# A change to a kernel

A Trainium2 kernel in raw Bass. Each change is traced through the code before it is run; then its result is given, and at the end why.

## The inputs

From the reference program:

~~~python
kernel_name = 'mk_gnn_resnorm_d1_gnn_r8_608c05'
~~~

The reference program's inputs, by name, type and shape:

~~~text
x: float32 [6250, 256]
src: int32 [200000]
dst: int32 [200000]
L0_gnn_W_gc: float32 [256, 256]
L0_gnn_b_gc: float32 [256]
L0_gnn_W_res: float32 [256, 256]
L0_gnn_b_res: float32 [256]
L0_gnn_Wg: float32 [256, 64]
L0_gnn_bg: float32 [64]
L0_gnn_w1: float32 [64, 256, 512]
L0_gnn_b1: float32 [64, 512]
L0_gnn_w2: float32 [64, 512, 256]
L0_gnn_b2: float32 [64, 256]
L0_gnn_gamma: float32 [256]
L0_gnn_beta: float32 [256]
~~~

## The kernel

This version passes the check below. Parts that the changes do not touch are left out, as marked.

~~~python
import concourse.bass as bass
from concourse import mybir
from contextlib import ExitStack
F32 = mybir.dt.float32
BF16 = mybir.dt.bfloat16
I32 = mybir.dt.int32
U32 = mybir.dt.uint32
I16 = mybir.dt.int16
ALU = mybir.AluOpType
ACT = mybir.ActivationFunctionType
AX = mybir.AxisListType
P = 128
N, D, EDGES = 6250, 256, 200000
H, EX, TOPK, CAP = 512, 64, 2, 1024
BN_EPS = LN_EPS = 1e-5
NT = -(-N // P)
LAST = N - (NT - 1) * P
NPAD = NT * P
EB = -(-EDGES // (P * P))
EFULL = EDGES // P
ETAIL = EDGES - EFULL * P
CPG = 8
COLS = EB * P
GCOLS = COLS // CPG
RING = 6
HOTS = 2
STEPS = -(-(-(-EDGES // P)) // (CPG * RING))
GROUPS = STEPS * RING
HB = 16
HQ = 4
HSTEPS = -(-(-(-EDGES // P)) // (HQ * HB))
SLOTCH = CAP // P
SC = EX * SLOTCH
MAIN = 3
TG = 7
NB = NT // TG
PAD_SRC = NPAD - 1
PAD_DST = 50 * P
UNUSED = 1.0e6
POOL_SCALES = tuple(range(2, NB))
DVE_NORMS = 4
DK, HK = D // P, H // P
def graph_moe_kernel(nc, x, src, dst, W_gc, b_gc, W_res, b_res, Wg, bg, w1, b1, w2, b2, gamma, beta, out):
    ctx = ExitStack()
    with ctx:
        def sb(name, shape, dt=F32):
            return ctx.enter_context(nc.sbuf_tensor(name, shape, dt))
        def sem(name):
            return ctx.enter_context(nc.semaphore(name))
        table = nc.dram_tensor("table", (NPAD, D), F32, kind="Internal").ap()
        nodes = nc.dram_tensor("nodes", (NPAD, D), F32, kind="Internal").ap()
        y2 = nc.dram_tensor("y2", (TOPK * NPAD, D), F32, kind="Internal").ap()
# ... lines 53 to 59 left out
        iota_b = sb("iota_b", [P, P], BF16)
        iota_s = sb("iota_s", [P, SC], I16)
        zeros = sb("zeros", [P, 2 * D])
        wgc = sb("wgc", [P, DK, D])
# ... lines 64 to 75 left out
        high0 = RING // 2 * CPG * (D + 1)
        stage = sb("stage", [P, high0 + CPG * P])
        ring_low = sb("ring", [P, RING // 2, CPG, D + 1])
        ring_high = stage[:, 0:high0].rearrange("p (q j r) -> p q j r", q=RING // 2, j=CPG)
        ring_idx = sb("ring_idx", [P, RING, CPG], I32)
        hot_low = sb("hot", [P, CPG, P])
        hot = (hot_low[:, :, :], stage[:, high0:high0 + CPG * P].rearrange("p (j d) -> p j d", j=CPG))
        slots = sb("slots", [P, 2, SC], I32)
        hotx = slots[:, :, :].rearrange("p a s -> p (a s)").bitcast(F32).rearrange("p (j d) -> p j d", j=CPG)
        dstx = sb("dstx", [P, CPG])
# ... lines 86 to 94 left out
        rs = sb("rs", [P, NT])
        tmp = sb("tmp", [P, NT])
        mS = sb("mS", [P, D])
        xS = sb("xS", [P, D])
        tS = sb("tS", [P, 4, P])
        yS = sb("yS", [P, D])
        ytS = sb("ytS", [P, DK, P])
        lg = sb("lg", [P, EX])
        v8 = sb("v8", [P, 8])
        i8 = sb("i8", [P, 8], U32)
        i8f = sb("i8f", [P, TOPK])
        pick = sb("pick", [P, TOPK, EX], BF16)
        picked = sb("picked", [P, EX], BF16)
        taken = sb("taken", [P, EX], BF16)
        tri = sb("tri", [P, P], BF16)
        ones_b = sb("ones_b", [P, P], BF16)
        junk = sb("junk", [P, TOPK, EX], BF16)
        rk = sb("rk", [P, TOPK])
        rki = sb("rki", [P, 3, TOPK], I32)
        rkf = sb("rkf", [P, 2, TOPK])
        qs = sb("qs", [P, TOPK])
        inval = sb("inval", [P, NT])
        hnum = sb("hnum", [P, TOPK, NT])
        sel = sb("sel", [P, TOPK, SC], BF16)
        lo1 = sb("lo1", [P, TOPK, 2, P], BF16)
        top = sb("top", [P, NT, TOPK])
        rank = sb("rank", [P, NT, TOPK])
        gate = sb("gate", [P, NT, TOPK])
        tok_f = stage[:, 0:SC]
        tok_t = stage[:, SC:2 * SC]
        gidx, sidx = slots[:, 0, :], slots[:, 1, :]
        nch_f = sb("nch_f", [1, EX])
        nch_i = sb("nch_i", [1, EX], I32)
        b1r = sel[0:EX, :, :].rearrange("p k s -> p (k s)").bitcast(F32)
        b1T = sb("b1T", [P, HK, EX])
        b1e = sb("b1e", [P, HK])
        w1s = stage[:, 0:2 * DK * H].rearrange("p (b k h) -> p b k h", b=2, k=DK)
        w2s = stage[:, 2 * DK * H:4 * DK * H].rearrange("p (b j d) -> p b j d", b=2, j=HK)
        b2s = stage[:, 4 * DK * H:4 * DK * H + 2 * D].rearrange("p (b d) -> p b d", b=2)
        ybuf = stage[:, 0:4 * TG * D].rearrange("p (b k t d) -> p b k t d", b=2, k=TOPK, t=TG)
        sq = stage[:, 0:2 * TG * D].rearrange("p (b t d) -> p b t d", b=2, t=TG)
        arena = ring_low[:, :, :, :].rearrange("p a b c -> p (a b c)")
        taken_to = [0]
        def piece(n):
            taken_to[0] += n
            return arena[:, taken_to[0] - n:taken_to[0]]
        xg = piece(2 * MAIN * D).rearrange("p (b k d) -> p b k d", b=2, k=MAIN)
        xgT = piece(MAIN * D).rearrange("p (k c r) -> p k c r", k=MAIN, c=DK)
        h1 = piece(MAIN * H).rearrange("p (k j r) -> p k j r", k=MAIN, j=HK)
        outs = piece(2 * MAIN * D).rearrange("p (b k d) -> p b k d", b=2, k=MAIN)
        xgx = piece(D)
        xgTx = piece(D).rearrange("p (c r) -> p c r", c=DK)
        late = hot_low[:, :, :].rearrange("p a b -> p (a b)")
        gb = late[:, 0:2 * D].rearrange("p (a d) -> p a d", a=2)
        h1x = late[:, 2 * D:2 * D + H].rearrange("p (j r) -> p j r", j=HK)
        outx = mS
        mean, var, vroot, scale = xS, yS, tS[:, 0:DK, :].rearrange("p c r -> p (c r)"), tS[:, DK:2 * DK, :].rearrange("p c r -> p (c r)")
        slot_idx = sb("slot_idx", [P, 2, 2, MAIN], I32)
# ... lines 153 to 155 left out
        banks = [ctx.enter_context(nc.psum_tensor(f"bank{i}", [P, 512], F32)) for i in range(8)]
        lo_hot = stage[:, 0:HQ * HB * P // 2].bitcast(BF16).rearrange("p (b c n) -> p b c n", b=HQ, c=HB)
        hi0 = HQ * HB * P // 2
        hi_hot = stage[:, hi0:hi0 + HQ * HB * NT // 2].bitcast(BF16).rearrange("p (b c t) -> p b c t", b=HQ, c=HB)
        s0 = 2 * TG * D
        SFX = 656
        sfx = stage[0:1, s0:s0 + 2 * SFX].rearrange("o (a g) -> o a g", a=2)
        code_f = stage[0:1, s0 + 2 * SFX:s0 + 2 * SFX + GCOLS]
        sfx_one = code[:, :].bitcast(F32)
        scaled = stage[:, 0:2 * TG * D].rearrange("p (b t d) -> p b t d", b=2, t=TG)
        ini = sem("ini")
        const_p = sem("const_p")
        const_d = sem("const_d")
        src_loaded, dst_loaded, x_loaded, w_loaded = sem("src_loaded"), sem("dst_loaded"), sem("x_loaded"), sem("w_loaded")
        srch_f, dst_f = sem("srch_f"), sem("dst_f")
        tr_done, tr_copied = sem("tr_done"), sem("tr_copied")
        hi_diff, lo_ready, hi_ready, hist_mm = sem("hi_diff"), sem("lo_ready"), sem("hi_ready"), sem("hist_mm")
        mm_tr, mm_red, mm_row, nb_done, base_ready = sem("mm_tr"), sem("mm_red"), sem("mm_row"), sem("nb_done"), sem("base_ready")
        deg_ready, deg_sqrt, rs_ready = sem("deg_ready"), sem("deg_sqrt"), sem("rs_ready")
        h_ready = sem("h_ready")
        table_buf = [sem("table_buf0"), sem("table_buf1")]
        acc_zero = sem("acc_zero")
        code_ready = sem("code_ready")
        idx_ready = sem("idx_ready")
        gath = [sem(f"gath{q}") for q in range(RING)]
        hot_ready, group_mm, acc_added = sem("hot_ready"), sem("group_mm"), sem("acc_added")
        lo_rep, high_ones = sem("lo_rep"), sem("high_ones")
        hotx_ready, groupx_mm = sem("hotx_ready"), sem("groupx_mm")
        nd_recip, nd_root = sem("nd_recip"), sem("nd_root")
        nd_deg, nd_sqrt, nd_in, nd_tr, nd_t = sem("nd_deg"), sem("nd_sqrt"), sem("nd_in"), sem("nd_tr"), sem("nd_t")
        nd_proj, nd_y, nd_yst, nd_ytr, nd_yt, nd_logit = (sem("nd_proj"), sem("nd_y"), sem("nd_yst"), sem("nd_ytr"),
                                                          sem("nd_yt"), sem("nd_logit"))
        nd_pick, nd_rank, nd_sel, nd_slot = sem("nd_pick"), sem("nd_rank"), sem("nd_sel"), sem("nd_slot")
        y2_zeroed = sem("y2_zeroed")
        nd_stored = sem("nd_stored")
        slots_mm = sem("slots_mm")
        tables_done, gb_in, gap_ready, exp_ready = sem("tables_done"), sem("gb_in"), sem("gap_ready"), sem("exp_ready")
        b1_t = sem("b1_t")
        w1_in, w2_in, b2_in = ([sem(f"{w}_in{par}") for par in range(2)] for w in ("w1", "w2", "b2"))
        gathered = [[sem(f"gathered{par}{k}") for k in range(MAIN)] for par in range(2)]
        scattered = [[sem(f"scattered{par}{k}") for k in range(MAIN)] for par in range(2)]
        row_copied = sem("row_copied")
        slot_copied, tokens_t, tokens_s = sem("slot_copied"), sem("tokens_t"), sem("tokens_s")
        l1_done = [sem(f"l1_done{k}") for k in range(MAIN)]
        l2_done = [sem(f"l2_done{k}") for k in range(MAIN)]
        h1_ready, out_ready = sem("h1_ready"), sem("out_ready")
        xtra_copied, xtra_gathered, xtra_t, xtra_s = sem("xtra_copied"), sem("xtra_gathered"), sem("xtra_t"), sem("xtra_s")
        xtra_l1, xtra_h, xtra_l2, xtra_out, xtra_scattered = (sem("xtra_l1"), sem("xtra_h"), sem("xtra_l2"), sem("xtra_out"),
                                                              sem("xtra_scattered"))
        xtra_all, pool_starts = sem("xtra_all"), sem("pool_starts")
        y2_in = [sem("y2_in0"), sem("y2_in1")]
        combined, mean_mm, centered, squared, sq_used, var_mm = (sem("combined"), sem("mean_mm"), sem("centered"),
                                                                 sem("squared"), sem("sq_used"), sem("var_mm"))
        var_ready, var_sqrt, lnvar_ready, lnvar_sqrt = sem("var_ready"), sem("var_sqrt"), sem("lnvar_ready"), sem("lnvar_sqrt")
        scale_ready, pool_scaled, roots_ready, normed_d = sem("scale_ready"), sem("pool_scaled"), sem("roots_ready"), sem("normed_d")
        xbeta, normed, stored = sem("xbeta"), sem("normed"), sem("stored")
        def nth(e, par):
            return e // 2 if isinstance(e, int) else (e - par) // 2
        def landed(e, par):
            return nth(e, par) * 16 + 16
        def prior_scatter(e, par):
            return nth(e, par) * 16
        def out_bank(k):
            return banks[6 + k % 2][:, 0:D]
        def ring(q):
            return ring_low[:, q, :, :] if q < RING // 2 else ring_high[:, q - RING // 2, :, :]
        block = ctx.enter_context(nc.Block())
        T_BANKS = (4, 5, 6, 7)
        NTR = -(-EB // 4)
        LISTS = 3
        def group_code(eng, g):
            return eng.value_load(code[0:1, bass.ds(g, 1)], min_val=0, max_val=(1 << 24) - 1)
        def field(eng, c, k):
            return nc.s_assert_within(eng.snap((c >> (6 * k)) & 63), 0, NT if k > 1 else NT - 1,
                                      skip_runtime_bounds_check_because="the tables hold tiles below NT")
        def a_tile(t):
            return nc.s_assert_within(t, 0, NT - 1, skip_runtime_bounds_check_because="the codes hold tiles below NT")
        DEPTH = 3
        def ticks_of_group(eng, c, tick):
            before = field(eng, c, 2)
            now = field(eng, c, 3)
            with eng.If(now > before):
                i = a_tile(before)
                def behind(k, stage):
                    with eng.If(i > k - 1):
                        stage(nc.s_assert_within(i - k, 0, NT - 1 - k,
                                                 skip_runtime_bounds_check_because="the branch holds it above zero"))
                tick(i, behind)
        def last_ticks(eng, tick):
            i = field(eng, group_code(eng, GROUPS - 1), 3)
            with eng.If(i < NT):
                with eng.Fori(i, NT) as t:
                    t = a_tile(t)
                    def behind(k, stage):
                        with eng.If(t > k - 1):
                            stage(nc.s_assert_within(t - k, 0, NT - 1 - k,
                                                     skip_runtime_bounds_check_because="the branch holds it above zero"))
                    tick(t, behind)
            for t in range(NT, NT + DEPTH):
                def behind(k, stage):
                    if t - k < NT:
                        stage(t - k)
                tick(None, behind)
        def inv_sqrt(dve, r, s, d):
            dve.reciprocal(r, s)
            dve.drain()
            dve.tensor_tensor(s, r, r, ALU.mult)
            dve.drain()
            dve.tensor_tensor(s, s, d, ALU.mult)
            dve.drain()
            dve.tensor_scalar(s, s, -0.5, 1.5, ALU.mult, ALU.add)
            dve.drain()
            dve.tensor_tensor(r, r, s, ALU.mult)
        @block.sync
        def _(sp):
# ... lines 271 to 279 left out
            sp.dma_start(wgc[:, :, :], W_gc.rearrange("(k p) n -> p k n", p=P)).then_inc(w_loaded, 16)
            sp.dma_start(wres[:, :, :], W_res.rearrange("(k p) n -> p k n", p=P)).then_inc(w_loaded, 16)
            sp.dma_start(wg[:, :, :], Wg.rearrange("(k p) n -> p k n", p=P)).then_inc(w_loaded, 16)
            sp.dma_start(bias[:, :], b_gc.partition_broadcast(P)).then_inc(w_loaded, 16)
            sp.dma_start(yS[:, :], b_res.partition_broadcast(P)).then_inc(w_loaded, 16)
            sp.dma_start(bgb[:, :], bg.partition_broadcast(P)).then_inc(w_loaded, 16)
            sp.dma_start(b1r[:, :], b1).then_inc(w_loaded, 16)
            y2v = y2.rearrange("(p r) d -> p (r d)", p=P)
            with sp.Fori(0, TOPK * NPAD // P // 2) as i:
                sp.dma_start(y2v[:, bass.ds(i * (2 * D), 2 * D)], zeros[:, :]).then_inc(y2_zeroed, 16)
            sp.wait_ge(mm_red, 1)
            sp.dma_start(rng[0:1, 0, :], rng_f[:, 0, :]).then_inc(mm_row, 16)
            sp.dma_start(rng[0:1, 1, :], rng_f[:, 1, :]).then_inc(mm_row, 16)
            for g in range(NB):
                sp.wait_ge(h_ready, g + 1)
                tv = table[g * TG * P:(g + 1) * TG * P, :].rearrange("(t p) r -> p t r", p=P)
                sp.dma_start(tv, scaled[:, g % 2, :, :]).then_inc(table_buf[g % 2], 16)
            def weights(e, par, first):
                if not first:
                    for k in range(MAIN):
                        sp.wait_ge(l1_done[k], e - 1)
                sp.dma_start(w1s[:, par, :, :], w1[bass.ds(e, 1), :, :].rearrange("o (k p) h -> p (o k) h", p=P)).then_inc(w1_in[par], 16)
                if not first:
                    for k in range(MAIN):
                        sp.wait_ge(l2_done[k], e - 1)
                    sp.wait_ge(out_ready, MAIN * e - MAIN)
                sp.dma_start(w2s[:, par, :, :], w2[bass.ds(e, 1), :, :].rearrange("o (j p) d -> p (o j) d", p=P)).then_inc(w2_in[par], 16)
                sp.dma_start(b2s[:, par, :], b2[bass.ds(e, 1), :].rearrange("o d -> (o d)").partition_broadcast(P)).then_inc(b2_in[par], 16)
            sp.wait_ge(tables_done, 1)
            sp.dma_start(gb[:, 0, :], gamma.partition_broadcast(P)).then_inc(gb_in, 16)
            sp.dma_start(gb[:, 1, :], beta.partition_broadcast(P)).then_inc(gb_in, 16)
            weights(0, 0, True)
            weights(1, 1, True)
            with sp.Fori(1, EX // 2) as i:
                weights(i * 2, 0, False)
                weights(i * 2 + 1, 1, False)
            for par in range(2):
                for k in range(MAIN):
                    sp.wait_ge(scattered[par][k], 16 * EX // 2)
            sp.wait_ge(xtra_all, 1)
            for k in range(MAIN):
                sp.wait_ge(l2_done[k], EX)
            sp.wait_ge(out_ready, MAIN * EX)
            y2t = y2.rearrange("(k t p) d -> p k t d", k=TOPK, p=P)
            for g in range(NB):
                if g >= 2:
                    sp.wait_ge(combined, g - 1)
                for k in range(TOPK):
                    sp.dma_start(ybuf[:, g % 2, k, :, :], y2t[:, k, g * TG:(g + 1) * TG, :]).then_inc(y2_in[g % 2], 16)
            for g in range(NB):
                sp.wait_ge(normed, g + 1)
                if g == NB - 1:
                    sp.wait_ge(normed_d, 1)
                full = TG if g < NB - 1 else TG - 1
                r = g * TG * P
                sp.dma_start(out[r:r + full * P, :].rearrange("(t p) d -> p t d", p=P), acc[:, g * TG:g * TG + full, 0:D]).then_inc(stored, 16)
            sp.dma_start(out[(NT - 1) * P:N, :], acc[0:LAST, NT - 1, 0:D]).then_inc(stored, 16)
            sp.wait_ge(stored, 16 * (NB + 1))
        @block.gpsimd
        def _(pool):
            pool.iota(iota_f[:, :], pattern=[[1, P]], base=0, channel_multiplier=0,
# ... lines 341 to 343 left out
            pool.iota(pcol[:, :], pattern=[[0, 1]], base=0, channel_multiplier=1,
                      allow_small_or_imprecise_dtypes=True).then_inc(const_p, 1)
            pool.iota(iota_s[:, :], pattern=[[1, SC]], base=0, channel_multiplier=0,
                      allow_small_or_imprecise_dtypes=True).then_inc(const_p, 1)
            pool.iota(neg_tile[:, :], pattern=[[-P, NT]], base=0, channel_multiplier=0,
# ... lines 349 to 354 left out
            def hist(i, first):
                for q in range(HQ):
                    if not first:
                        pool.wait_ge(hist_mm, i * HQ + (q - HQ + 1))
                    pool.tensor_tensor(hi_hot[:, q, :, :],
                                       iota_f[:, 0:NT].unsqueeze(1).to_broadcast([P, HB, NT]),
                                       hiT[:, bass.ds((i * HQ + q) * HB, HB)].unsqueeze(2).to_broadcast([P, HB, NT]),
                                       ALU.subtract).then_inc(hi_diff, 1)
# ... lines 363 to 365 left out
            pool.wait_ge(rs_ready, 1)
            pool.memset(acc[:, :, :], 0.0).then_inc(acc_zero, 1)
            node_reg, row_reg = pool.alloc_register("last_node"), pool.alloc_register("last_row")
            pool.reg_mov(node_reg, N - 1)
            pool.reg_mov(row_reg, TOPK * NPAD - 1)
            last_node, last_row = node_reg, row_reg
            def start():
                pool.sem_inc(pool_starts, 1)
            for q in range(2):
                pool.wait_ge(table_buf[q], 16 * ((NB + 1 - q) // 2))
            def gather(it, first):
                for q in range(RING):
                    if first and q == RING // 2:
                        pool.wait_ge(code_ready, 1)
                        pool.memset(ring_high[:, :, :, D:D + 1], 1.0).then_inc(high_ones, 1)
                    pool.wait_ge(idx_ready, it * RING + (q + 1))
                    if not first:
                        pool.wait_ge(acc_added, it * RING + (q - RING + 1))
                    start()
                    for j in range(CPG):
                        pool.indirect_dma_start(
                            out=ring(q)[:, j, 0:D], out_offset=None, in_=table[:, :],
                            in_offset=bass.IndirectOffsetOnAxis(ap=ring_idx[:, q, j:j + 1], axis=0),
                            bounds_check=last_node, oob_is_err=False).then_inc(gath[q], 16)
            gather(0, True)
            with pool.Fori(1, STEPS) as it:
                gather(it, False)
            pool.wait_ge(y2_zeroed, 16 * (TOPK * NPAD // P // 2))
            pool.wait_ge(tables_done, 1)
            pool.wait_ge(gb_in, 32)
            pool.wait_ge(nd_stored, 16 * NT + 16)
            def load_slots(e, par, first):
                if not first:
                    pool.wait_ge(tokens_t, e - 1)
                    start()
                pool.tensor_copy(slot_idx[:, par, 0, :], gidx[:, bass.ds(e * SLOTCH, MAIN)]).then_inc(slot_copied, 1)
                pool.wait_ge(slot_copied, e + 1)
                start()
                for k in range(MAIN):
                    pool.indirect_dma_start(
                        out=xg[:, par, k, :], out_offset=None, in_=nodes[:, :],
                        in_offset=bass.IndirectOffsetOnAxis(ap=slot_idx[:, par, 0, k:k + 1], axis=0),
                        bounds_check=last_node, oob_is_err=False).then_inc(gathered[par][k], 16)
            def store_slots(e, par, first):
                if not first:
                    for k in range(MAIN):
                        pool.wait_ge(scattered[par][k], prior_scatter(e, par))
                    start()
                pool.tensor_copy(slot_idx[:, par, 1, :], sidx[:, bass.ds(e * SLOTCH, MAIN)]).then_inc(row_copied, 1)
                pool.wait_ge(row_copied, e + 1)
                start()
                for k in range(MAIN):
                    pool.wait_ge(out_ready, e * MAIN + (k + 1))
                    start()
                    pool.indirect_dma_start(
                        out=y2[:, :], out_offset=bass.IndirectOffsetOnAxis(ap=slot_idx[:, par, 1, k:k + 1], axis=0),
                        in_=outs[:, par, k, :], in_offset=None,
                        bounds_check=last_row, oob_is_err=False).then_inc(scattered[par][k], 16)
            nextra = pool.alloc_register("pool_nextra")
            pool.reg_mov(nextra, 0)
            def extra_chunks(e, nch):
                with pool.If(nch > MAIN):
                    with pool.Fori(MAIN, nch) as k:
                        col = nc.s_assert_within(e * SLOTCH + k, 0, SC - 1,
                                                 skip_runtime_bounds_check_because="no expert has more than SLOTCH chunks")
                        pool.reg_add(nextra, nextra, 1)
                        n = pool.snap(nextra, min_val=1, max_val=EX * SLOTCH)
                        pool.tensor_copy(xtra_idx[:, 0:1], gidx[:, bass.ds(col, 1)])
                        pool.tensor_copy(xtra_idx[:, 1:2], sidx[:, bass.ds(col, 1)]).then_inc(xtra_copied, 1)
                        pool.wait_ge(xtra_copied, n)
                        start()
                        pool.indirect_dma_start(
                            out=xgx[:, :], out_offset=None, in_=nodes[:, :],
                            in_offset=bass.IndirectOffsetOnAxis(ap=xtra_idx[:, 0:1], axis=0),
                            bounds_check=last_node, oob_is_err=False).then_inc(xtra_gathered, 16)
                        pool.wait_ge(xtra_out, n)
                        start()
                        pool.indirect_dma_start(
                            out=y2[:, :], out_offset=bass.IndirectOffsetOnAxis(ap=xtra_idx[:, 1:2], axis=0),
                            in_=outx[:, :], in_offset=None,
                            bounds_check=last_row, oob_is_err=False).then_inc(xtra_scattered, 16)
                        pool.wait_ge(xtra_scattered, n * 16)
                        start()
            def chunks_of(e):
                return pool.value_load(nch_i[0:1, bass.ds(e, 1)], min_val=1, max_val=SLOTCH)
            def expert(e, par, first, ahead=True):
                extra_chunks(e, chunks_of(e))
                if ahead:
                    load_slots(e + 2, par, False)
                store_slots(e, par, first)
            load_slots(0, 0, True)
            load_slots(1, 1, True)
            expert(0, 0, True)
            expert(1, 1, True)
            with pool.Fori(1, EX // 2 - 1) as i:
                expert(i * 2, 0, False)
                expert(i * 2 + 1, 1, False)
            expert(EX - 2, 0, False, False)
            expert(EX - 1, 1, False, False)
            pool.drain().then_inc(xtra_all, 1)
            for t in range(NB):
                pool.tensor_tensor(xs[:, t * TG:(t + 1) * TG, :], xs[:, t * TG:(t + 1) * TG, :],
                                   gb[:, 1, :].unsqueeze(1).to_broadcast([P, TG, D]), ALU.add).then_inc(xbeta, 1)
            pool.wait_ge(scale_ready, 1)
            for g in POOL_SCALES:
                yv = acc[:, g * TG:(g + 1) * TG, 0:D]
                pool.tensor_tensor(yv, yv, scale[:, :].unsqueeze(1).to_broadcast([P, TG, D]), ALU.mult).then_inc(pool_scaled, 1)
        @block.scalar
        def _(act):
            n = 0
            for which in range(LISTS):
                target = (loT, hiT, dstT)[which]
                for c in range(NTR):
                    w = min(4, EB - 4 * c) * P
                    act.wait_ge(tr_done, n + 1)
                    act.activation(target[:, c * 512:c * 512 + w], banks[T_BANKS[n % 4]][:, 0:w], ACT.Copy).then_inc(tr_copied, 1)
                    n += 1
            def hist(i, first):
                for q in range(HQ):
                    if not first:
                        act.wait_ge(hist_mm, i * HQ + (q - HQ + 1))
                    act.activation(lo_hot[:, q, :, :],
                                   loT[:, bass.ds((i * HQ + q) * HB, HB)].unsqueeze(2).to_broadcast([P, HB, P]),
                                   ACT.Copy).then_inc(lo_rep, 1)
            act.wait_ge(srch_f, 2)
            hist(0, True)
            with act.Fori(1, HSTEPS) as i:
                hist(i, False)
            act.wait_ge(deg_ready, 1)
# ... lines 495 to 501 left out
            def indices(it, q, first):
                if not first:
                    act.wait_ge(gath[q], it * (16 * CPG))
                act.activation(ring_idx[:, q, :], srcT[:, bass.ds((it * RING + q) * CPG, CPG)], ACT.Copy).then_inc(idx_ready, 1)
# ... lines 506 to 511 left out
                def transposed_y(t):
                    act.wait_ge(nd_ytr, t + 1)
                    act.activation(ytS[:, :, :], banks[5][:, 0:D], ACT.Copy).then_inc(nd_yt, 1)
# ... lines 515 to 518 left out
                def keep_y(t):
                    act.wait_ge(nd_y, t + 1)
                    act.dma_start(nodes[bass.ds(t * P, P), :], yS[:, :]).then_inc(nd_stored, 16)
                    act.activation(acc[:, bass.ds(t, 1), 0:D], yS[:, :], ACT.Copy).then_inc(nd_yst, 1)
# ... lines 523 to 533 left out
            LEAD = RING
            for q in range(LEAD):
                indices(0, q, True)
            def step(it, first):
                for q in range(RING):
                    ahead = q + LEAD
                    indices(it + ahead // RING, ahead % RING, first and ahead < RING)
                    ticks_of_group(act, group_code(act, it * RING + q), tick)
# ... lines 542 to 552 left out
            def expert(e, first):
                act.drain()
                act.activation(b1e[:, :], b1T[:, :, bass.ds(e, 1)], ACT.Copy)
                act.drain()
                nch = act.value_load(nch_i[0:1, bass.ds(e, 1)], min_val=1, max_val=SLOTCH)
                with act.If(nch > MAIN):
                    with act.Fori(MAIN, nch) as k:
                        act.reg_add(nextra, nextra, 1)
                        n = act.snap(nextra, min_val=1, max_val=EX * SLOTCH)
                        act.wait_ge(xtra_l1, n)
                        for j in range(HK):
                            last = act.activation(h1x[:, j, :], banks[5][:, j * P:(j + 1) * P], ACT.Gelu,
                                                  bias=b1e[:, j:j + 1])
                        last.then_inc(xtra_h, 1)
                for k in range(MAIN):
                    act.wait_ge(l1_done[k], e + 1)
                    if not first:
                        act.wait_ge(l2_done[k], e)
                    for j in range(HK):
                        last = act.activation(h1[:, k, j, :], banks[2 + k][:, j * P:(j + 1) * P], ACT.Gelu,
                                              bias=b1e[:, j:j + 1])
                    last.then_inc(h1_ready, 1)
# ... lines 575 to 584 left out
            def normalise(g):
                act.wait_ge(roots_ready, g + 1)
                for t in range(TG if g < NB - 1 else TG - DVE_NORMS):
                    tile = g * TG + t
                    last = act.activation(acc[:, tile, 0:D], acc[:, tile, 0:D], ACT.Identity, bias=deg[:, tile:tile + 1],
                                          scale=rs[:, tile:tile + 1])
                last.then_inc(normed, 1)
# ... lines 592 to 598 left out
        def _(dve):
# ... lines 600 to 617 left out
            dve.wait_ge(src_loaded, 48)
            s_lo, s_hi = stage[:, 0:COLS].bitcast(I32), stage[:, COLS:2 * COLS].bitcast(I32)
            flat = raw_src[:, :, :].rearrange("p b e -> p (b e)")
            dve.tensor_scalar(s_lo, flat, P - 1, None, ALU.bitwise_and)
            dve.drain()
            dve.tensor_copy(stage[:, 2 * COLS:3 * COLS], s_lo).then_inc(srch_f, 1)
            dve.tensor_scalar(s_hi, flat, 7, None, ALU.arith_shift_right)
            dve.drain()
            dve.tensor_copy(stage[:, 3 * COLS:4 * COLS], s_hi).then_inc(srch_f, 1)
            dve.wait_ge(dst_loaded, 48)
            dstf = srcT[:, :]
# ... lines 629 to 634 left out
            def hist(i, first):
                for q in range(HQ):
                    dve.wait_ge(lo_rep, i * HQ + (q + 1))
                    dve.tensor_tensor(lo_hot[:, q, :, :], iota_b[:, :].unsqueeze(1).to_broadcast([P, HB, P]),
                                      lo_hot[:, q, :, :], ALU.is_equal).then_inc(lo_ready, 1)
                    dve.wait_ge(hi_diff, i * HQ + (q + 1))
                    dve.tensor_scalar(hi_hot[:, q, :, :], hi_hot[:, q, :, :], 0.0, None, ALU.is_equal).then_inc(hi_ready, 1)
# ... lines 642 to 651 left out
            def scale_nodes(g):
                if g >= 2:
                    dve.wait_ge(table_buf[g % 2], 16 * (g // 2))
                for t in range(TG):
                    tile = g * TG + t
                    last = dve.tensor_scalar(scaled[:, g % 2, t, :], xs[:, tile, :], rs[:, tile:tile + 1], None, ALU.mult)
                last.then_inc(h_ready, 1)
# ... lines 659 to 702 left out
            def one_hots(it, q, first=False):
                g = it * RING + q
                if not (first and q < HOTS):
                    dve.wait_ge(group_mm, it * RING + (q - HOTS + 1))
                dve.tensor_scalar(dstq[:, q % HOTS, :], dstT[:, bass.ds(g * CPG, CPG)], neg_base[:, bass.ds(g, 1)], None, ALU.add)
                dve.drain()
                dve.tensor_tensor(hot[q % HOTS], iota_b[:, :].unsqueeze(1).to_broadcast([P, CPG, P]),
                                  dstq[:, q % HOTS, :].unsqueeze(2).to_broadcast([P, CPG, P]), ALU.is_equal).then_inc(hot_ready, 1)
# ... lines 711 to 731 left out
                def project(t):
                    r = rs[:, bass.ds(t, 1)]
                    dve.wait_ge(nd_root, t + 1)
                    dve.wait_ge(nd_proj, t + 1)
                    dve.wait_ge(nd_stored, t * 16 + 16)
                    dve.wait_ge(nd_yst, t + 1)
                    dve.tensor_tensor(yS[:, :], banks[4][:, D:2 * D], bias[:, :], ALU.add)
                    dve.drain()
                    dve.scalar_tensor_tensor(yS[:, :], banks[4][:, 0:D], r, yS[:, :], ALU.mult, ALU.add).then_inc(nd_y, 1)
# ... lines 741 to 799 left out
                    elif not final:
                        one_hots(it + 1, 0)
                    c = group_code(dve, g)
                    first_tile = extras(g, c)
                    dve.drain()
                    dve.wait_ge(group_mm, g + 1)
                    dve.tensor_tensor(acc[:, bass.ds(first_tile, 1), :], acc[:, bass.ds(first_tile, 1), :],
                                      banks[q % 2][:, 0:D + 1], ALU.add).then_inc(acc_added, 1)
                    ticks_of_group(dve, c, tick)
            step(0, True)
            with dve.Fori(1, STEPS - 1) as it:
                step(it, False)
            step(STEPS - 1, False, True)
            last_ticks(dve, tick)
            dve.wait_ge(slots_mm, 1)
            dve.tensor_scalar(tok_t, banks[6][:, :], float(P), -float(P), ALU.mult, ALU.add)
            dve.drain()
            dve.tensor_tensor(tok_f, tok_t, banks[7][:, :], ALU.add)
            dve.drain()
            dve.tensor_scalar(tok_t, tok_f, 0.0, UNUSED, ALU.is_lt, ALU.mult)
            dve.drain()
            dve.tensor_tensor(tok_f, tok_f, tok_t, ALU.add)
            dve.drain()
            dve.tensor_copy(sidx[:, :], tok_f)
            dve.tensor_scalar(tok_t, tok_f, float(NPAD), -float(NPAD), ALU.is_ge, ALU.mult)
            dve.drain()
            dve.tensor_tensor(tok_f, tok_f, tok_t, ALU.add)
            dve.drain()
            dve.tensor_copy(gidx[:, :], tok_f)
            dve.tensor_scalar(nch_f[:, :], banks[5][0:1, 2 * P:2 * P + EX], float(CAP), float(P - 1), ALU.min, ALU.add)
            dve.drain()
            dve.tensor_copy(nch_i[:, :], nch_f[:, :])
            dve.drain()
            dve.tensor_scalar(nch_i[:, :], nch_i[:, :], 7, None, ALU.arith_shift_right)
            dve.drain()
            dve.tensor_scalar(nch_f[:, :], nch_i[:, :], 1.0, None, ALU.max)
            dve.drain()
            dve.tensor_copy(nch_i[:, :], nch_f[:, :])
            dve.memset(xg[:, :, :, :], 0.0)
            dve.memset(xgx[:, :], 0.0)
            dve.drain().then_inc(tables_done, 1)
            dve.tensor_tensor(gate[:, :, 1], top[:, :, 1], top[:, :, 0], ALU.subtract).then_inc(gap_ready, 1)
            dve.wait_ge(exp_ready, 1)
            dve.tensor_scalar(gate[:, :, 0], gate[:, :, 1], 1.0, None, ALU.add)
            dve.drain()
            dve.reciprocal(gate[:, :, 0], gate[:, :, 0])
            dve.drain()
            dve.tensor_tensor(gate[:, :, 1], gate[:, :, 1], gate[:, :, 0], ALU.mult)
            dve.tensor_scalar(rank[:, :, :], rank[:, :, :], float(CAP), None, ALU.is_lt)
            dve.drain()
            dve.tensor_tensor(gate[:, :, :], gate[:, :, :], rank[:, :, :], ALU.mult)
            def to_sbuf(e):
                dve.wait_ge(tokens_t, e + 1)
                dve.tensor_copy(xgT[:, 0:2, :, :], banks[0][:, :])
                dve.tensor_copy(xgT[:, 2, :, :], banks[1][:, 0:D]).then_inc(tokens_s, 1)
            nextra = dve.alloc_register("dve_nextra")
            dve.reg_mov(nextra, 0)
            def extra_chunks(e, par, nch):
                with dve.If(nch > MAIN):
                    with dve.Fori(MAIN, nch) as k:
                        dve.reg_add(nextra, nextra, 1)
                        n = dve.snap(nextra, min_val=1, max_val=EX * SLOTCH)
                        dve.wait_ge(xtra_t, n)
                        dve.tensor_copy(xgTx[:, :, :], banks[1][:, D:2 * D]).then_inc(xtra_s, 1)
                        dve.wait_ge(b2_in[par], landed(e, par))
                        dve.wait_ge(xtra_l2, n)
                        dve.tensor_tensor(outx[:, :], banks[6][:, 0:D], b2s[:, par, :], ALU.add).then_inc(xtra_out, 1)
            def expert(e, par, first, final=False):
                nch = dve.value_load(nch_i[0:1, bass.ds(e, 1)], min_val=1, max_val=SLOTCH)
                extra_chunks(e, par, nch)
                if not final:
                    to_sbuf(e + 1)
                dve.wait_ge(b2_in[par], landed(e, par))
                for k in range(MAIN):
                    dve.wait_ge(l2_done[k], e + 1)
                    if not first:
                        dve.wait_ge(scattered[par][k], prior_scatter(e, par))
                    dve.tensor_tensor(outs[:, par, k, :], out_bank(k), b2s[:, par, :], ALU.add).then_inc(out_ready, 1)
            to_sbuf(0)
            expert(0, 0, True)
            expert(1, 1, True)
            with dve.Fori(1, EX // 2 - 1) as i:
                expert(i * 2, 0, False)
                expert(i * 2 + 1, 1, False)
            expert(EX - 2, 0, False)
            expert(EX - 1, 1, False, True)
            dve.drain()
            for g in range(NB):
                dve.wait_ge(y2_in[g % 2], 16 * TOPK * (g // 2 + 1))
                for k in range(TOPK):
                    for t in range(TG):
                        tile = g * TG + t
                        last = dve.scalar_tensor_tensor(acc[:, tile, 0:D], ybuf[:, g % 2, k, t, :], gate[:, tile, k:k + 1],
                                                        acc[:, tile, 0:D], ALU.mult, ALU.add)
                    if k == 0:
                        dve.drain()
                last.then_inc(combined, 1)
            dve.wait_ge(mean_mm, 1)
            dve.tensor_scalar(mean[:, :], banks[0][:, 0:D], 1.0 / N, None, ALU.mult)
            dve.drain()
            for g in range(NB):
                yv = acc[:, g * TG:(g + 1) * TG, 0:D]
                dve.tensor_tensor(yv, yv, mean[:, :].unsqueeze(1).to_broadcast([P, TG, D]), ALU.subtract).then_inc(centered, 1)
            dve.wait_ge(var_mm, 1)
            dve.tensor_scalar(var[:, :], banks[1][:, 0:D], 1.0 / N, BN_EPS, ALU.mult, ALU.add).then_inc(var_ready, 1)
            dve.wait_ge(var_sqrt, 1)
            inv_sqrt(dve, scale[:, :], vroot[:, :], var[:, :])
            dve.drain()
            dve.tensor_tensor(scale[:, :], scale[:, :], gb[:, 0, :], ALU.mult).then_inc(scale_ready, 1)
            dve.drain()
            def group_roots(g):
                v, root = deg[:, g * TG:(g + 1) * TG], rs[:, g * TG:(g + 1) * TG]
                dve.wait_ge(lnvar_sqrt, g + 1)
                inv_sqrt(dve, root, tmp[:, g * TG:(g + 1) * TG], v)
                dve.drain()
                dve.scalar_tensor_tensor(v, mv[:, g * TG:(g + 1) * TG, 0], -1.0, root, ALU.mult, ALU.mult).then_inc(roots_ready, 1)
            dve.wait_ge(xbeta, NB)
            for g in range(NB):
                yv = acc[:, g * TG:(g + 1) * TG, 0:D]
                if g in POOL_SCALES:
                    dve.wait_ge(pool_scaled, POOL_SCALES.index(g) + 1)
                else:
                    dve.tensor_tensor(yv, yv, scale[:, :].unsqueeze(1).to_broadcast([P, TG, D]), ALU.mult)
                    dve.drain()
                dve.tensor_tensor(yv, yv, xs[:, g * TG:(g + 1) * TG, :], ALU.add)
                dve.drain()
                for t in range(TG):
                    dve.bn_stats(stats[:, t, :], acc[:, g * TG + t, 0:D])
                dve.drain()
                for t in range(TG):
                    dve.bn_aggr(mv[:, g * TG + t, :], stats[:, t, :])
                dve.drain()
                dve.tensor_scalar(deg[:, g * TG:(g + 1) * TG], mv[:, g * TG:(g + 1) * TG, 1], LN_EPS, None,
                                  ALU.add).then_inc(lnvar_ready, 1)
                if g:
                    group_roots(g - 1)
            group_roots(NB - 1)
# ... lines 937 to 942 left out
        def _(pe):
            pe.wait_ge(const_d, 1)
            n = 0
            for which in range(LISTS):
                if which < 2:
                    pe.wait_ge(srch_f, which + 1)
                    lists = stage[:, (2 + which) * COLS:(3 + which) * COLS]
                else:
                    pe.wait_ge(dst_f, 1)
# ... lines 952 to 964 left out
            def hist(i, first, final=False):
                for q in range(HQ):
                    pe.wait_ge(lo_ready, i * HQ + (q + 1))
                    pe.wait_ge(hi_ready, i * HQ + (q + 1))
                    for c in range(HB):
                        last = pe.matmul(banks[0][:, 0:NT], lo_hot[:, q, c, :], hi_hot[:, q, c, :],
                                         start=first and q == 0 and c == 0, stop=final and q == HQ - 1 and c == HB - 1,
                                         skip_group_check=True)
                    last.then_inc(hist_mm, 1)
# ... lines 974 to 982 left out
            def multiply(bank, hots, q, done):
                for j in range(CPG):
                    last = pe.matmul(bank[:, 0:D + 1], hots[:, j, :], ring(q)[:, j, :], start=j == 0, stop=j == CPG - 1)
                last.then_inc(done, 1)
# ... lines 987 to 989 left out
                def places(t):
                    pe.wait_ge(nd_pick, t + (DEPTH + 1))
                    pe.matmul(banks[2][:, 5 * EX:6 * EX], tri[:, :], picked[:, :], start=True, stop=False)
                    pe.matmul(banks[2][:, 5 * EX:6 * EX], ones_b[:, :], taken[:, :], start=False, stop=True).then_inc(nd_rank, 1)
                behind(2, places)
                def slots(t):
                    pe.wait_ge(nd_sel, t + (DEPTH + 1))
                    for k in range(TOPK):
                        for a in range(2):
                            last = pe.matmul(banks[6 + a][:, :], lo1[:, k, a, :], sel[:, k, :], start=False, stop=False,
                                             skip_group_check=True)
                    last.then_inc(nd_slot, 1)
# ... lines 1002 to 1008 left out
                def transpose_y(t):
                    pe.wait_ge(nd_y, t + 1)
                    for k in range(DK):
                        last = pe.transpose(banks[5][:, k * P:(k + 1) * P], yS[:, k * P:(k + 1) * P], ident[:, :])
                    last.then_inc(nd_ytr, 1)
# ... lines 1014 to 1021 left out
                def logits(t):
                    pe.wait_ge(nd_yt, t + 1)
                    for k in range(DK):
                        last = pe.matmul(banks[5][:, D:D + EX], ytS[:, k, :], wg[:, k, :], start=k == 0, stop=k == DK - 1)
                    last.then_inc(nd_logit, 1)
# ... lines 1027 to 1035 left out
            for a in range(2):
                pe.matmul(banks[6 + a][:, :], zb[:, 0:P], zb[:, 0:SC], start=True, stop=False, skip_group_check=True)
            def step(it, first):
                for q in range(RING):
# ... lines 1040 to 1060 left out
            for a in range(2):
                last = pe.matmul(banks[6 + a][:, :], zb[:, 0:P], zb[:, 0:SC], start=False, stop=True, skip_group_check=True)
            pe.matmul(banks[5][:, 2 * P:2 * P + EX], ones_b[:, :], taken[:, :], start=True, stop=True).then_inc(slots_mm, 1)
            nextra = pe.alloc_register("pe_nextra")
            pe.reg_mov(nextra, 0)
            def transpose_tokens(e, par):
                for k in range(MAIN):
                    pe.wait_ge(gathered[par][k], prior_scatter(e, par) + 16)
                    for c in range(DK):
                        last = pe.transpose(banks[k // 2][:, (k % 2) * D + c * P:(k % 2) * D + (c + 1) * P],
                                            xg[:, par, k, c * P:(c + 1) * P], ident[:, :])
                last.then_inc(tokens_t, 1)
            def first_layer(bank, par, xt, done):
                for j in range(HK):
                    for c in range(DK):
                        last = pe.matmul(bank[:, j * P:(j + 1) * P], w1s[:, par, c, j * P:(j + 1) * P], xt[:, c, :],
                                         start=c == 0, stop=c == DK - 1)
                last.then_inc(done, 1)
            def second_layer(dst, par, h, *done):
                for j in range(HK):
                    last = pe.matmul(dst, h[:, j, :], w2s[:, par, j, :], start=j == 0, stop=j == HK - 1)
                return last
            def expert(e, par, first, final=False):
                nch = pe.value_load(nch_i[0:1, bass.ds(e, 1)], min_val=1, max_val=SLOTCH)
                pe.wait_ge(w1_in[par], landed(e, par))
                pe.wait_ge(tokens_s, e + 1)
                with pe.If(nch > MAIN):
                    with pe.Fori(MAIN, nch) as k:
                        pe.reg_add(nextra, nextra, 1)
                        n = pe.snap(nextra, min_val=1, max_val=EX * SLOTCH)
                        pe.wait_ge(w2_in[par], landed(e, par))
                        if not first:
                            pe.wait_ge(out_ready, e * MAIN)
                        pe.wait_ge(xtra_gathered, n * 16)
                        for c in range(DK):
                            last = pe.transpose(banks[1][:, D + c * P:D + (c + 1) * P], xgx[:, c * P:(c + 1) * P], ident[:, :])
                        last.then_inc(xtra_t, 1)
                        pe.wait_ge(xtra_s, n)
                        first_layer(banks[5], par, xgTx, xtra_l1)
                        pe.wait_ge(xtra_h, n)
                        second_layer(banks[6][:, 0:D], par, h1x).then_inc(xtra_l2, 1)
                        pe.wait_ge(xtra_out, n)
                        pe.transpose(banks[5][:, 0:P], ident[:, :], ident[:, :])
                for k in range(MAIN):
                    if k == 0:
                        first_layer(banks[2 + k], par, xgT[:, k, :, :], l1_done[k])
                    else:
                        with pe.If(nch > k):
                            first_layer(banks[2 + k], par, xgT[:, k, :, :], l1_done[k])
                        with pe.Else():
                            pe.sem_inc(l1_done[k], 1)
                if not final:
                    transpose_tokens(e + 1, 1 - par)
                pe.wait_ge(w2_in[par], landed(e, par))
                if not first:
                    pe.wait_ge(out_ready, e * MAIN)
                for k in range(MAIN):
                    pe.wait_ge(h1_ready, e * MAIN + (k + 1))
                    if k == 0:
                        second_layer(out_bank(k), par, h1[:, k, :, :]).then_inc(l2_done[k], 1)
                    else:
                        with pe.If(nch > k):
                            if k == 2:
                                pe.wait_ge(out_ready, e * MAIN + 1)
                            second_layer(out_bank(k), par, h1[:, k, :, :]).then_inc(l2_done[k], 1)
                        with pe.Else():
                            pe.sem_inc(l2_done[k], 1)
            transpose_tokens(0, 0)
            expert(0, 0, True)
            expert(1, 1, False)
            with pe.Fori(1, EX // 2 - 1) as i:
                expert(i * 2, 0, False)
                expert(i * 2 + 1, 1, False)
            expert(EX - 2, 0, False)
            expert(EX - 1, 1, False, True)
            for g in range(NB):
                pe.wait_ge(combined, g + 1)
                for t in range(TG):
                    tile = g * TG + t
                    last = pe.matmul(banks[0][:, 0:D], (ones_last if tile == NT - 1 else ones)[:, :], acc[:, tile, 0:D],
                                     start=tile == 0, stop=tile == NT - 1)
            last.then_inc(mean_mm, 1)
            for g in range(NB):
                pe.wait_ge(squared, g + 1)
                for t in range(TG):
                    tile = g * TG + t
                    last = pe.matmul(banks[1][:, 0:D], (ones_last if tile == NT - 1 else ones)[:, :], sq[:, g % 2, t, :],
                                     start=tile == 0, stop=tile == NT - 1)
                last.then_inc(sq_used, 1)
            pe.drain().then_inc(var_mm, 1)
_INS = ['x', 'src', 'dst', 'L0_gnn_W_gc', 'L0_gnn_b_gc', 'L0_gnn_W_res', 'L0_gnn_b_res', 'L0_gnn_Wg', 'L0_gnn_bg',
        'L0_gnn_w1', 'L0_gnn_b1', 'L0_gnn_w2', 'L0_gnn_b2', 'L0_gnn_gamma', 'L0_gnn_beta']
_OUTS = [((6250, 256), 'float32')]
def kernel(**inputs):
    import numpy as _np
    import concourse.bacc as _bacc
    from concourse import mybir as _mybir
# ... lines 1158 to 1160 left out
    for name in _INS:
        a = _np.ascontiguousarray(inputs[name])
        arrays[f"in_{name}_dram"] = a
        args.append(nc.dram_tensor(f"in_{name}_dram", a.shape, _mybir.dt.from_np(a.dtype), kind="ExternalInput").ap())
    for i, (shape, dtype) in enumerate(_OUTS):
        dt = _mybir.dt.from_np(_np.dtype(dtype))
        args.append(nc.dram_tensor(f"out_{i}_dram", shape, dt, kind="ExternalOutput").ap())
# ... lines 1168 to 1171 left out
~~~

## The check

Each version is built for the chip and then run in the instruction-level simulator with its race detector on. The run must end, and the outputs must be finite and agree with the reference within bounds. A version can fail by a data race, a semaphore race, a deadlock, NaN or inf, wrong values, a read of memory that it has not written, or a refusal by the build. The simulator fills memory that was never written with NaN and refuses most reads of bytes that still belong to an earlier tile.

## Change 1, to the kernel above

~~~diff
--- before.py
+++ after.py
@@ -120,8 +120,8 @@
         top = sb("top", [P, NT, TOPK])
         rank = sb("rank", [P, NT, TOPK])
         gate = sb("gate", [P, NT, TOPK])
-        tok_f = stage[:, 0:SC]
-        tok_t = stage[:, SC:2 * SC]
+        tok_f = hot_low[:, :, :].rearrange("p j d -> p (j d)")[:, 0:SC]
+        tok_t = hot_low[:, :, :].rearrange("p j d -> p (j d)")[:, SC:2 * SC]
         gidx, sidx = slots[:, 0, :], slots[:, 1, :]
         nch_f = sb("nch_f", [1, EX])
         nch_i = sb("nch_i", [1, EX], I32)
@@ -188,7 +188,7 @@
         nd_pick, nd_rank, nd_sel, nd_slot = sem("nd_pick"), sem("nd_rank"), sem("nd_sel"), sem("nd_slot")
         y2_zeroed = sem("y2_zeroed")
         nd_stored = sem("nd_stored")
-        slots_mm = sem("slots_mm")
+        slots_mm, tokens_clear, slots_ready = sem("slots_mm"), sem("tokens_clear"), sem("slots_ready")
         tables_done, gb_in, gap_ready, exp_ready = sem("tables_done"), sem("gb_in"), sem("gap_ready"), sem("exp_ready")
         b1_t = sem("b1_t")
         w1_in, w2_in, b2_in = ([sem(f"{w}_in{par}") for par in range(2)] for w in ("w1", "w2", "b2"))
@@ -305,11 +305,12 @@
                     sp.wait_ge(out_ready, MAIN * e - MAIN)
                 sp.dma_start(w2s[:, par, :, :], w2[bass.ds(e, 1), :, :].rearrange("o (j p) d -> p (o j) d", p=P)).then_inc(w2_in[par], 16)
                 sp.dma_start(b2s[:, par, :], b2[bass.ds(e, 1), :].rearrange("o d -> (o d)").partition_broadcast(P)).then_inc(b2_in[par], 16)
+            sp.wait_ge(slots_mm, 1)
+            weights(0, 0, True)
+            weights(1, 1, True)
             sp.wait_ge(tables_done, 1)
             sp.dma_start(gb[:, 0, :], gamma.partition_broadcast(P)).then_inc(gb_in, 16)
             sp.dma_start(gb[:, 1, :], beta.partition_broadcast(P)).then_inc(gb_in, 16)
-            weights(0, 0, True)
-            weights(1, 1, True)
             with sp.Fori(1, EX // 2) as i:
                 weights(i * 2, 0, False)
                 weights(i * 2 + 1, 1, False)
@@ -391,9 +392,12 @@
             with pool.Fori(1, STEPS) as it:
                 gather(it, False)
             pool.wait_ge(y2_zeroed, 16 * (TOPK * NPAD // P // 2))
-            pool.wait_ge(tables_done, 1)
-            pool.wait_ge(gb_in, 32)
             pool.wait_ge(nd_stored, 16 * NT + 16)
+            pool.wait_ge(slots_mm, 1)
+            pool.memset(xg[:, :, :, :], 0.0).then_inc(tokens_clear, 1)
+            pool.memset(xgx[:, :], 0.0).then_inc(tokens_clear, 1)
+            pool.wait_ge(tokens_clear, 2)
+            pool.wait_ge(slots_ready, 1)
             def load_slots(e, par, first):
                 if not first:
                     pool.wait_ge(tokens_t, e - 1)
@@ -455,6 +459,7 @@
                 store_slots(e, par, first)
             load_slots(0, 0, True)
             load_slots(1, 1, True)
+            pool.wait_ge(tables_done, 1)
             expert(0, 0, True)
             expert(1, 1, True)
             with pool.Fori(1, EX // 2 - 1) as i:
@@ -463,6 +468,7 @@
             expert(EX - 2, 0, False, False)
             expert(EX - 1, 1, False, False)
             pool.drain().then_inc(xtra_all, 1)
+            pool.wait_ge(gb_in, 32)
             for t in range(NB):
                 pool.tensor_tensor(xs[:, t * TG:(t + 1) * TG, :], xs[:, t * TG:(t + 1) * TG, :],
                                    gb[:, 1, :].unsqueeze(1).to_broadcast([P, TG, D]), ALU.add).then_inc(xbeta, 1)
@@ -825,7 +831,7 @@
             dve.drain()
             dve.tensor_tensor(tok_f, tok_f, tok_t, ALU.add)
             dve.drain()
-            dve.tensor_copy(gidx[:, :], tok_f)
+            dve.tensor_copy(gidx[:, :], tok_f).then_inc(slots_ready, 1)
             dve.tensor_scalar(nch_f[:, :], banks[5][0:1, 2 * P:2 * P + EX], float(CAP), float(P - 1), ALU.min, ALU.add)
             dve.drain()
             dve.tensor_copy(nch_i[:, :], nch_f[:, :])
@@ -835,8 +841,6 @@
             dve.tensor_scalar(nch_f[:, :], nch_i[:, :], 1.0, None, ALU.max)
             dve.drain()
             dve.tensor_copy(nch_i[:, :], nch_f[:, :])
-            dve.memset(xg[:, :, :, :], 0.0)
-            dve.memset(xgx[:, :], 0.0)
             dve.drain().then_inc(tables_done, 1)
             dve.tensor_tensor(gate[:, :, 1], top[:, :, 1], top[:, :, 0], ALU.subtract).then_inc(gap_ready, 1)
             dve.wait_ge(exp_ready, 1)
@@ -905,6 +909,7 @@
             dve.wait_ge(var_sqrt, 1)
             inv_sqrt(dve, scale[:, :], vroot[:, :], var[:, :])
             dve.drain()
+            dve.wait_ge(gb_in, 32)
             dve.tensor_tensor(scale[:, :], scale[:, :], gb[:, 0, :], ALU.mult).then_inc(scale_ready, 1)
             dve.drain()
             def group_roots(g):
@@ -1126,6 +1131,7 @@
                         with pe.Else():
                             pe.sem_inc(l2_done[k], 1)
             transpose_tokens(0, 0)
+            pe.wait_ge(tables_done, 1)
             expert(0, 0, True)
             expert(1, 1, False)
             with pe.Fori(1, EX // 2 - 1) as i:
~~~

### Trace

1. Hunks in order.
- `tok_f`, `tok_t` move from `stage[:, 0:2*SC]` to the two halves of a flat view of `hot_low`.
- Semaphores `tokens_clear` and `slots_ready` are added.
- SP: `weights(0, 0, True)` and `weights(1, 1, True)` move ahead of `tables_done`, behind a new `sp.wait_ge(slots_mm, 1)`. They touch `w1s`, `w2s`, `b2s`.
- Pool: waits on `tables_done` and `gb_in` leave the start of the expert phase. A wait on `slots_mm`, memsets of `xg` and `xgx`, `tokens_clear` at 2 and `slots_ready` at 1 come in.
- Pool: `tables_done` now stands before `expert(0, ...)`, and `gb_in` before the `xbeta` loop.
- DVE: `slots_ready` goes on the `gidx` copy, the two memsets go, and a wait on `gb_in` precedes the use of `gb[:, 0, :]`.
- PE: `tables_done` is waited for after `transpose_tokens(0, 0)`.

2. Sizes of the moved scratch. `hot_low` is [128, 8, 128] F32, 1024 columns. SC = 64 * 8 = 512, so `tok_f` is 0:512 and `tok_t` 512:1024, which fits exactly. `late` already flattens the same tensor with the same kind of rearrange. No SBUF is added.

3. Does a reader of `hot_low` remain when DVE writes `tok_t`? Readers are the PE matmuls on `hots[:, j, :]`. DVE runs `dve.wait_ge(slots_mm, 1)` first, and that increment sits on a PE matmul issued after all group matmuls. The Trainium skill's TensorE page states that matmuls complete in program order, so the wait covers them. DVE's own `one_hots` writes were consumed by those matmuls.

4. Does anything overwrite the scratch too early? `gb` is `late[:, 0:512]`, the bytes of `tok_f`; `h1x` is 512:1024, the bytes of `tok_t`. The gb DMAs still follow `sp.wait_ge(tables_done, 1)`, and that increment is on a `dve.drain()` after the last `tok_f` read (the `gidx` copy). ACT writes `h1x` only after `xtra_l1`, raised inside PE's `expert`, now behind PE's own `tables_done` wait. Both overlaps are ordered.

5. Early weight loads. `w1s` covers stage 0:2048, `w2s` 2048:4096, `b2s` 4096:4608. `ring_high` is stage 0:6168 and `hot[1]` is 6168:7192. Only `ring_high` overlaps among the late users, and its readers are the `multiply` matmuls, done at `slots_mm`. The gathers into it must land before those matmuls; PE's wait on `gath` is in the left-out part of `step`, untouched.
Older users: `scaled` (0:3584) was read by SP's table DMAs; pool waits `table_buf` before the gathers, the gathers feed PE, and PE raises `slots_mm`. `lo_hot` and `hi_hot` were used before the histogram ended, earlier still.
Does DVE touch stage between `slots_mm` and `tables_done`? The former `tok_f` and `tok_t` did, at 0:1024, inside `w1s`; the move removes precisely that. The printed lines there now touch only `hot_low`, `slots`, `nch_f` and `nch_i`. Nothing left in the window collides.

6. Pool memsets. The arena is `ring_low`, 6168 columns. `xg` is 0:1536; then `xgT` to 2304, `h1` to 3840, `outs` to 5376, `xgx` to 5632. PE's last reads of `ring_low` precede `slots_mm`, and the gathers fed those reads. So the pool memsets after `pool.wait_ge(slots_mm, 1)` overwrite dead bytes. `xgT`, `h1` and `outs` are not in the range.

7. Can a gather land before its zero fill? The skill's GPSIMD page says consecutive Pool instructions are not a barrier between the cores, so program order alone would not do. Here each memset increments `tokens_clear`, and `pool.wait_ge(tokens_clear, 2)` needs both. Only then does `load_slots(0, 0, True)` gather into `xg[:, 0, k, :]`. Out-of-range rows keep the zeros, as with the DVE memsets. `xgx` is gathered later still, on the same side of the wait.

8. Are the tables written when pool reads them? `load_slots` copies `gidx[:, 0:3]` for e = 0 and `gidx[:, 8:11]` for e = 1, after `slots_ready`, which sits on the full `gidx` copy itself. `sidx` is read in `store_slots` and `extra_chunks`, `nch_i` in `chunks_of`; all follow `pool.wait_ge(tables_done, 1)`, placed after the two loads and before `expert(0, 0, True)`. For e = 2..63 the later `load_slots` calls come inside `expert`. `nodes` remains covered by `nd_stored`, and `y2` by `y2_zeroed`.

9. PE now can transpose before `tables_done`. `gathered` used to imply it; now it implies `slots_ready`. The transposes write banks 0 and 1 (k = 0, 1 in bank 0; k = 2 in bank 1, columns 0:256). Could DVE still be reading a group sum there? `acc_added` reads `banks[q % 2]`, earlier on DVE than the `gidx` copy, with drains between, so `slots_ready` follows them. Between `slots_ready` and `tables_done` DVE's only PSUM read is `banks[5][0:1, 256:320]`, another bank. No collision arises.

10. Then `expert(0, 0, True)` on PE: `pe.value_load(nch_i...)` is behind the new `pe.wait_ge(tables_done, 1)`. Bank 5 is written only in the extra loop, also behind it, so the DVE read of bank 5 is finished. Banks 6 and 7 were read by DVE for `tok_f` before the drain, so second-layer writes are safe. ACT's `value_load` of `nch_i` stands after left-out lines that the change does not touch; its link is not guessed at.

11. `gb` readers: pool's `gb[:, 1, :]` follows `pool.wait_ge(gb_in, 32)`, two DMAs of 16, and DVE's `gb[:, 0, :]` follows `dve.wait_ge(gb_in, 32)`. Both replace what the old pool wait gave, to Pool directly and to DVE transitively. The full count is needed in each case, so the two DMAs sharing the semaphore cannot be mistaken for one.

12. Deadlock? `slots_mm` depends on the gathers, not on weights. SP waits `slots_mm`, issues six DMAs, then waits `tables_done`. DVE reaches `tables_done` with `slots_mm` alone. Pool's memsets need `slots_mm`; its loads need `slots_ready`; PE's transposes need `gathered`; DVE's `to_sbuf(0)` needs `tokens_t` and comes after `tables_done`. Pool's `gb_in` wait comes after its experts, and SP issues gb before the steady weight loop. No cycle closes.

13. Semaphores: `slots_mm` has one increment and three waiters at 1; `slots_ready` one increment; `tokens_clear` is waited for at its total of 2. About 127 exist in the printed lists, under the 256 on the core, of which some are reserved. The Pool memsets write SBUF only, which is legal.

14. Weighing: no fault was met. The riskiest new access is the early `w1s` write over stage 0:2048, closed by `sp.wait_ge(slots_mm, 1)` together with `tok_f` moving to `hot_low`; next is PE's early transpose into banks 0 and 1, closed by `slots_ready` standing after the last `acc_added`. The remaining doubt lies in left-out ACT and PE lines. The forecast is that the version passes.

Verdict before the run: it passes the check (chance of passing: 89 in 100).

### Result

The version passed the check.

## Why change 1 passed

A near version failed with a data race:

~~~text
RaceCondition: Single-core race (core 0)
READ(nch_i) without proper synchronization with prior op WRITE(nch_i) which is DVE instruction #2570, but this READ is only synchronized with DVE instructions through #2565.
Prior Instruction I-7124 : DVE TensorCopy out=[dt.int32@nch_i_set:[[64, 1], [1, 64]]] in=[dt.float32@nch_f_set:[[64, 1], [1, 64]]] 
Current Instruction I-9565 :  PE TensorLoad out=[R[PE_tmp_load_nch_i_9564]] in=[dt.int32@nch_i_set:[[64, 1], [1, 1]]] 
~~~

From that version to this one:

~~~diff
--- before.py
+++ after.py
@@ -1132,4 +1132,5 @@
                             pe.sem_inc(l2_done[k], 1)
             transpose_tokens(0, 0)
+            pe.wait_ge(tables_done, 1)
             expert(0, 0, True)
             expert(1, 1, False)
~~~

The easiest place to break is the first PE read of `nch_i`. Before the change, Pool waited `tables_done` before it gathered, so PE's wait on `gathered` inside `transpose_tokens(0, 0)` also covered DVE's `nch_i` writes. Now Pool gathers after `slots_ready`, which sits on the `gidx` copy. DVE writes `nch_i` after that copy, so `gathered` no longer says anything about the counts.

The new `pe.wait_ge(tables_done, 1)` before `expert(0, 0, True)` restores the link: its increment sits on the `dve.drain()` after the last `dve.tensor_copy(nch_i[:, :], nch_f[:, :])`.

The near version lacks only that line. Its message names PE's TensorLoad of `nch_i` against a DVE TensorCopy from `nch_f`, instruction #2570, with PE synchronized only through #2565. Five non-drain DVE instructions follow the `gidx` copy up to the final `nch_i` copy, so #2565 is likely the `gidx` copy. `pe.wait_ge(tokens_s, e + 1)` comes after the `value_load`, too late to help. The deciding rule, from the code and the message: a wait covers the producer only up to the instruction that carries the increment. Pool's own read has the matching `pool.wait_ge(tables_done, 1)`.

The trace in hindsight. The forecast was right. Step 10 decided it: it put `pe.value_load(nch_i...)` behind the new PE wait, and step 9 had noted that `gathered` now implies only `slots_ready`. Step 13's count is true of the printed kernel, whose lists create 127; the change adds `tokens_clear` and `slots_ready`, which makes 129. The arena and stage offsets, the six early weight DMAs and the three `slots_mm` waiters recount correctly. Steps 5 and 10 left the `gath` wait in `step` and ACT's link to `nch_i` to left-out lines; the pass settles both for the checker on this run, not for the chip.

To carry over. When a consumer's start is moved from a late completion semaphore to an earlier one, check every engine that got its ordering through that consumer, and find for each later table read a wait, its engine's own or one that reaches it through another engine, on an increment carried by the last write itself, by a later compute instruction of the writing engine or by a drain after it.
